# A change to a kernel

A Trainium2 kernel in raw Bass. Each change is traced through the code before it is run; then its result is given, and at the end why.

## The inputs

From the reference program:

~~~python
kernel_name = 'mk_prb_d1_jaxref_r4_b26716'
_drawn_inputs = setup_inputs
def setup_inputs(seed: int=0):
    np.random.seed(seed)
    _w = jnp.asarray
    def _L0_attn_setup():
        import jax, jax.numpy as jnp
        import numpy as np
        import math
        D_MODEL = 512
        NUM_HEADS = 16
        HEAD_DIM = D_MODEL // NUM_HEADS
        key = jax.random.key(seed)
        k_x, k_wqkv, k_bqkv, k_wo, k_bo = jax.random.split(key, 5)
        B, S = (2, 512)
        scale = 1.0 / math.sqrt(D_MODEL)
        return {'x': jax.random.normal(k_x, (B, S, D_MODEL), dtype=jnp.float32), 'w_qkv': jax.random.normal(k_wqkv, (3 * D_MODEL, D_MODEL), dtype=jnp.float32) * scale, 'b_qkv': jax.random.normal(k_bqkv, (3 * D_MODEL,), dtype=jnp.float32) * 0.01, 'w_out': jax.random.normal(k_wo, (D_MODEL, D_MODEL), dtype=jnp.float32) * scale, 'b_out': jax.random.normal(k_bo, (D_MODEL,), dtype=jnp.float32) * 0.01}
    _L0_attn_in = _L0_attn_setup()
    def _L0_ffn_setup():
        import jax, jax.numpy as jnp
        import numpy as np
        HIDDEN = 512
        INTER = 1408
        B, S = (2, 512)
        def _ternary(key, shape):
            return jax.random.randint(key, shape, -1, 2).astype(jnp.float32)
        key = jax.random.key(seed)
        ks = jax.random.split(key, 7)
        x = jax.random.normal(ks[0], (B, S, HIDDEN), dtype=jnp.float32)
        gate_w = _ternary(ks[1], (INTER, HIDDEN))
        up_w = _ternary(ks[2], (INTER, HIDDEN))
        down_w = _ternary(ks[3], (HIDDEN, INTER))
        gate_s = jax.random.uniform(ks[4], (INTER,), minval=0.01, maxval=0.1, dtype=jnp.float32)
        up_s = jax.random.uniform(ks[5], (INTER,), minval=0.01, maxval=0.1, dtype=jnp.float32)
        down_s = jax.random.uniform(ks[6], (HIDDEN,), minval=0.01, maxval=0.1, dtype=jnp.float32)
        return {'x': x, 'gate_w': gate_w, 'up_w': up_w, 'down_w': down_w, 'gate_s': gate_s, 'up_s': up_s, 'down_s': down_s}
    _L0_ffn_in = _L0_ffn_setup()
    _d = {'L0_attn_x': _L0_attn_in['x'], 'L0_attn_w_qkv': _L0_attn_in['w_qkv'], 'L0_attn_b_qkv': _L0_attn_in['b_qkv'], 'L0_attn_w_out': _L0_attn_in['w_out'], 'L0_attn_b_out': _L0_attn_in['b_out'], 'L0_ffn_gate_w': _L0_ffn_in['gate_w'], 'L0_ffn_up_w': _L0_ffn_in['up_w'], 'L0_ffn_down_w': _L0_ffn_in['down_w'], 'L0_ffn_gate_s': _L0_ffn_in['gate_s'], 'L0_ffn_up_s': _L0_ffn_in['up_s'], 'L0_ffn_down_s': _L0_ffn_in['down_s']}
    _x0 = _d['L0_attn_x']
    _d['L0_attn_x'] = jax.random.normal(jax.random.fold_in(jax.random.key(seed), 1), (16, 512, 512), dtype=_x0.dtype)
    del _x0
    return _d
def setup_inputs(seed=0):
    import zlib
    import numpy as np
    out = dict(_drawn_inputs(seed))
    spreads = {}
    factors = {'L0_attn_b_qkv': 8.0, 'L0_attn_b_out': 8.0}
    for name, (base, spread) in spreads.items():
        noise = np.random.default_rng([zlib.crc32(name.encode()), seed]).standard_normal(out[name].shape)
        drawn = base * np.exp(spread * noise) if base else spread * noise
        out[name] = jnp.asarray(drawn.astype(out[name].dtype))
    for name, factor in factors.items():
        out[name] = (out[name] * factor).astype(out[name].dtype)
    return out
~~~

## The kernel

This version passes the check below. Parts that the changes do not touch are left out, as marked.

~~~python
from collections import Counter
from contextlib import ExitStack
import concourse.bass as bass
from concourse import mybir
ACT = mybir.ActivationFunctionType
ALU = mybir.AluOpType
AX = mybir.AxisListType
BF16 = mybir.dt.bfloat16
F16 = mybir.dt.float16
F32 = mybir.dt.float32
I32 = mybir.dt.int32
MAX = bass.bass_isa.ReduceOp.max
D = 512
NB = 16
NH = 16
F = 1408
NI = F // 128
# ... lines 18 to 20 left out
NW = 4
NS = 4
POW2 = 0x7F800000
PASSES = ((0, 0), (0, 1), (1, 0))
# ... lines 25 to 33 stand in the diff
    "max": (265, 400, 540, 670), "exp": (350, 455, 570, 680), "ph": (290, 400, 505, 612), "pl": (260, 390, 535, 662),
# ... lines 35 to 43 stand in the diff
           "ffl": 4000, "tr": 3000, "pk": 5500, "yl": 2900, "ys": 3000, "pt": 2700}
AT = 17000
UNIT = 1795
PV_LATE = 13000
LEAD = 20000
EARLY = 8000
# ... lines 50 to 55 stand in the diff
PE_BIAS = ("pe", "mm", ("bias",), 3)
QUEUED = {"wqk32": 1300, "ffl": 900, "pk": 3900, "tr": 1300, "pt": 2000, "bias_o": 1500, "scale_d": 1500}
# ... lines 58 to 60 left out
def cell_units(c):
    G, c = divmod(c, len(CELLS))
# ... lines 63 to 68 left out
class Plan:
# ... lines 70 to 72 left out
        self.before = {}
        self.held = [None] * NW
        self.gu_units = {}
# ... lines 76 to 79 left out
        self.free = dict.fromkeys(self.order, 0)
        self.halves = []
        self.units = []
        self.last = {}
# ... lines 84 to 99 left out
        if step in ("ffw", "ffd"):
            return t[k[0] >= 8]
        if step in ("wqk_hi", "wqk_lo"):
            return t[k[1]]
        if step in ("max", "exp", "ph", "pl"):
            return t[ORDER[k[0] % 16][0]]
        return t
    def add(self, due, engine, step, *after):
        self.waiting[engine, *step] = [due, {a for a in after if a}, 0]
# ... lines 109 to 118 left out
        due, _, at = self.waiting[key]
        self.ready[key[0]].append((due, at, key))
    def lay_out(self):
        for key, (_, after, _) in self.waiting.items():
# ... lines 123 to 125 left out
        for key, (_, after, _) in list(self.waiting.items()):
# ... lines 127 to 159 left out
    def emptied(self, bank):
        item = self.held[bank]
# ... lines 162 to 168 stand in the diff
        engine, step, *k = key
        item = self.begins(key)
        if item:
            bank = min(range(NW), key=self.emptied)
            self.banks[item] = bank
# ... lines 174 to 180 stand in the diff
        nominal = self.nominal(engine, step, *k)
        if step in SHARED.get(engine, ()):
            now = max(now, self.port)
            self.port = now + nominal
        self.free[engine] = now + nominal
# ... lines 186 to 193 left out
    def item(self, due, *item, after=()):
        kind, *k = item
        n, cost = MATMULS[kind]
        before = [("turn", *self.last[kind])] if kind in self.last else []
# ... lines 198 to 204 stand in the diff
                late.append(("dve", "wv_lo", m // 3))
            elif kind == "bias":
                late.append(("sp", "wo32", m))
            elif kind == "red" and m:
                late.append(("dve", "mid", *k))
            self.add(due + 0.01 * m, "pe", ("mm", item, m), *late)
        self.last[kind] = "pe", "mm", item, n - 1
        return self.last[kind], due + n * cost
    def chain(self, due, engine, step, *after):
        kind = engine, step[0]
        before = [("turn", *self.last[kind])] if kind in self.last else []
        self.last[kind] = (engine, *step)
        self.add(due, engine, step, *before, *after)
    def query_key(self, due, b, g, w):
        G = 4 * b + g
        mm, end = self.item(due, "qk", b, g, w, after=[self.transposed(4 * b + t) for t in range(4)] + [("sp", "pk", G - 1)] * (G > 1))
        free = [("sp", "pk", G - 1)] if G else []
# ... lines 222 to 226 left out
    def transposed(self, n):
        return ("sp", "tr", n) if n >= 4 else ("dve", "xTl", n)
    def largest(self, due, name, *after):
        self.item(due, "red", name, after=after)
        self.add(due, "dve", ("mid", name), ("pe", "mm", ("red", name), 0))
        return "pe", "mm", ("red", name), 1
    def value(self, due, b, t):
        free = [("pe", "pv", 4 * b - 1)] if b else []
        mm, end = self.item(due, "v", b, t, after=[self.transposed(4 * b + t)] + free)
        self.add(end - EARLY, "act", ("vh", b, t), mm)
        self.add(end - EARLY, "dve", ("vl", b, t), ("act", "vh", b, t))
    def output(self, due, b, t):
        n = 4 * b + t
        mm, end = self.item(due, "o", b, t, after=[("dve", "ol", 4 * b + 3), ("dve", "wo_lo", 3), ("pool", "ya", n)])
        self.add(end - EARLY, "dve", ("yf", b, t), mm, ("pool", "ya", n))
        self.add(end + 1500, "sp", ("ys", n), ("dve", "yf", b, t))
# ... lines 243 to 264 stand in the diff
    def normal(self, due, n):
        b = n // 4
# ... lines 267 to 272 left out
        if b == 0:
            mm, _ = self.item(due + 2500, "tx", n, after=[("dve", "nrm0", n), ("pool", "ident")])
            self.chain(due + 3000, "act", ("xTh", n), mm)
            self.chain(due + 3500, "dve", ("xTl", n), ("act", "xTh", n))
            return
# ... lines 278 to 284 stand in the diff
    def scores(self, u):
        G = u // 16
        due = AT + UNIT * u - LEAD + self.late(u)
        c = cell(u)
        units = cell_units(c)
        free = [("dve", "pl", cell_units(c - NS)[-1])] if c >= NS else []
# ... lines 291 to 297 left out
        for v in units:
            i, h = ORDER[v % 16]
            before = G - 2 if i == 3 else G - 1
            free = [("sp", "pt", before, i)] if before >= 0 else [("pe", "chk", i ^ 1)] * (i >= 2) if G == 0 else [PE_BIAS, ("pe", "chk", 4)]
            self.chain(due + 2000, "act", ("ph", v), ("dve", "rc2", u), *free)
        for v in units:
# ... lines 304 to 310 stand in the diff
        due = AT + UNIT * 16 * (G + 1) + PV_LATE + self.late(16 * G + 15)
        self.chain(due, "pe", ("pv", G), *(("sp", "pt", G, i) for i in range(4)), *(("dve", "vl", b, t) for t in range(4)))
        free = [("pe", "chk", n) for n in (7, 13, 14)] if G == 0 else [("pe", "mm", ("o", b - 1, 3), 11)] if G >= 5 and g else []
        self.chain(due, "act", ("oh", G), ("pe", "pv", G), *free)
        self.chain(due, "dve", ("ol", G), ("act", "oh", G))
    def start(self):
# ... lines 317 to 326 left out
        for half in range(2):
            for n in range(8):
# ... lines 329 to 394 stand in the diff
            spent += cost
# ... lines 396 to 403 left out
        for G in range(4 * b, 4 * b + 4):
# ... lines 405 to 411 left out
def sp_buffer(step, n=0, *k):
# ... lines 413 to 423 left out
        item, m = k
# ... lines 425 to 431 left out
        for step in steps:
# ... lines 433 to 436 left out
class Waits:
    def __init__(self, engine, sem):
        self.engine, self.sem, self.passed = engine, sem, {}
    def wait_ge(self, name, value):
        if value > self.passed.get(name, 0):
            self.passed[name] = value
            self.engine.wait_ge(self.sem[name], value)
def block_kernel(nc, x, w_qkvT, b_qkv, w_outT, b_out, gateT, upT, downT, gate_s, up_s, down_s, out):
# ... lines 445 to 451 stand in the diff
    xhl = [sb(f"xhl{i}", [128, 2, D], F16) for i in range(2)]
    xT = [sb(f"xT{i}", [128, 8, 512], F16) for i in range(2)]
    QK = [sb(f"QK{i}", [128, 4, 2, 512], F16) for i in range(2)]
    V = sb("V", [128, 4, 2, D], F16)
    PL = [sb(f"PL{i}", [128, 1024 * (i + 1)], F16) for i in range(4)]
# ... lines 457 to 464 stand in the diff
    scale_d = sb("scale_d", [128, D], F32)
    small = sb("small", [128, 256], F32)
    ident = sb("ident", [128, 128], F32)
# ... lines 468 to 473 stand in the diff
    PLv = [p[:, :].rearrange("p (j h k) -> p j h k", h=8, k=128) for p in (*PL, PL3)]
# ... lines 475 to 482 left out
    rstd = col(4)
# ... lines 484 to 487 left out
    bq = col(12)
    bqs = col(8)
    gs = col(NI)
    us = col(NI)
    gs2 = col(NI)
    gus = col(NI)
# ... lines 494 to 497 left out
    mxo = col(8)
    largest = col(1)
# ... lines 500 to 504 left out
    flag = col(3)
# ... lines 506 to 510 left out
    bnd = col(2)
# ... lines 512 to 524 stand in the diff
        return (ff_stage[n][:, part], Wgu[:, n // 4, n % 4, part]) if n < 8 else (dn_stage[n - 8], Wdn[:, n - 8, :])
# ... lines 526 to 542 left out
    sem = {name: ctx.enter_context(nc.semaphore(name.replace(" ", "_"))) for name in dict.fromkeys(name for name, _ in at.values())}
    for name in ("pool set", "dve set"):
        sem[name] = ctx.enter_context(nc.semaphore(name.replace(" ", "_")))
    def done(engine, *step):
        return at[engine, *step]
    def tile(item):
        return psW[plan.banks[item]]
    def bank_emptied(item):
        return done(*evacuation(plan.before[item]))
    def transposed(n):
        return done("sp", "tr", n) if n >= 4 else done("dve", "xTl", n)
# ... lines 554 to 565 left out
    with nc.Block() as block:
        @block.sync
        def _(e):
# ... lines 569 to 571 left out
            for step, *k in plan.order["sp"]:
                n = k[0] if k else 0
                if step == "x":
                    if n >= 6:
                        sp.wait_ge(*done("pool", "xl", n - 2))
                    elif n >= 4:
                        sp.wait_ge(*done("pe", "chk", n + 13))
                    load(x_tile(n)[:, :], x[128 * n:128 * (n + 1), :], step, n)
                elif step == "wqk32":
                    load(Wqk32[n], w_qkvT[128 * n:128 * (n + 1), 0:1024], step, n)
# ... lines 582 to 590 stand in the diff
                elif step == "gs":
# ... lines 592 to 598 left out
                elif step == "ffl":
# ... lines 600 to 602 left out
                    else:
                        m = n - 8
                        if m < 4:
                            sp.wait_ge(*done("pe", "tx", m))
                        load(ff_src(n)[0], downT[128 * m:128 * (m + 1), :], step, *k)
                elif step == "tr":
# ... lines 609 to 618 stand in the diff
                    b, g = divmod(n, 4)
                    sp.wait_ge(*done("dve", "ql", b, g, 0))
                    sp.wait_ge(*done("dve", "ql", b, g, 1))
# ... lines 622 to 628 left out
                elif step == "pt":
                    i = k[1]
                    sp.wait_ge(*done("dve", "pl", 16 * n + ORDER.index((i, 3))))
                    if n:
                        sp.wait_ge(*done("pe", "pv", n - 1))
                    else:
                        sp.wait_ge(*done("pe", "chk", 12))
                        for s in range(2):
# ... lines 637 to 645 stand in the diff
                elif step == "yl":
                    if n >= 4:
                        sp.wait_ge(*done("sp", "ys", n - 4))
                    else:
                        sp.wait_ge(*done("pe", "chk", 8 + n))
# ... lines 651 to 670 left out
                    e.sem_inc(r_step["sp"], 1)
                    e.dma_start(out[bass.ds(i * 128, 128), :], y[0][:, :]).then_inc(r_sem["store"], 16)
                    e.wait_ge(r_sem["store"], i * 16 + 16)
                    e.sem_inc(r_step["sp"], 1)
                    e.sem_inc(r_step["sp"], 1)
        @block.tensor
        def _(e):
            pe = Waits(e, sem)
            def items_matmul(item, k):
# ... lines 680 to 699 left out
                elif kind == "o":
                    b, t = key
                    g, (wl, xl) = k // 3, PASSES[k % 3]
                    if k == 0:
                        for n in range(4):
                            pe.wait_ge(*done("dve", "wo_lo", n))
# ... lines 706 to 729 stand in the diff
                n = item[1]
                if c == 0:
                    pe.wait_ge(*done("dve", "nrm0", n))
                    pe.wait_ge(*done("pool", "ident"))
# ... lines 734 to 738 left out
            def largest_of(item, k):
                name, ps = item[1], tile(item)
# ... lines 741 to 779 left out
                psV = tile(("pv", G))
# ... lines 781 to 801 left out
                    mm = e.matmul(tile(("bias",))[:, :], bvb[:, c, :], Wo32[c], start=(c == 0), stop=(c == 3))
# ... lines 803 to 833 left out
        def _(e):
# ... lines 835 to 863 left out
            for step, *k in plan.order["dve"]:
# ... lines 865 to 884 left out
                    e.tensor_tensor(to[:, 4:8, :], tile(("tx", n))[:, :].rearrange("p (c t) -> p c t", c=4), to[:, 0:4, :], op=ALU.subtract).then_inc(
                        sem["dve xTl"], 1)
# ... lines 887 to 889 left out
                    land(e.tensor_reduce(largest[0:cols, :], tile(("red", n))[0:cols, 0:128], axis=AX.X, op=ALU.max))
# ... lines 891 to 902 left out
                    land(e.tensor_copy(mxa, tile(("red", "qk"))[:, 128:134]))
# ... lines 904 to 921 left out
                    root_scale(slice(2, 3), tile(("red", "v"))[:, 128:129], 1.1 * 2.0 ** 29, 2.0 ** 15, step)
# ... lines 923 to 930 left out
                    root_scale(slice(3, 4), tile(("red", "o"))[:, 128:129], 1.1 * 2.0 ** 20, 2.0 ** 14, step)
# ... lines 932 to 939 left out
                    e.tensor_tensor(bias_o[:, :], tile(("bias",))[:, :], bias_o[:, :], op=ALU.add).then_inc(sem["dve bias"], 1)
# ... lines 941 to 963 left out
                    absmax(flag[:, 0:1], tile(("chk",))[:, 0:128]).then_inc(sem["dve flag"], 1)
# ... lines 965 to 968 left out
                    land(e.tensor_copy(flaga, tile(("red", "flag"))[:, 128:131]))
# ... lines 970 to 979 left out
                    e.scalar_tensor_tensor(stg[:, 2 * which + 1, :], tile(("qk", *k))[:, :], bias, stg[:, 2 * which, :], op0=ALU.add, op1=ALU.subtract).then_inc(
                        sem["dve ql"], 1)
# ... lines 982 to 985 left out
                elif step == "yf":
# ... lines 987 to 989 left out
                    e.scalar_tensor_tensor(y[t][:, :], tile(("o", *k))[:, :], s_out, y[t][:, :], op0=ALU.mult, op1=ALU.add).then_inc(sem["dve yf"], 1)
                elif step == "yt":
                    b, t = k
                    dve.wait_ge(*done("pe", "dn", b, t))
                    if b or t:
                        dve.wait_ge(*done("pool", "ya", 4 * b + t - 1))
                    else:
                        dve.wait_ge(*done("dve", "flag2"))
                        for s in range(2):
# ... lines 999 to 1014 stand in the diff
                    dve.wait_ge(*done("pe", "sn", cell_units(cell(u))[-1]))
                    dve.wait_ge(*done("pool", "mask"))
# ... lines 1017 to 1036 left out
                    e.scalar_tensor_tensor(oT[:, n % 5, 1, :], tile(("pv", n))[:, :], 2.0 ** -14, oT[:, n % 5, 0, :], op0=ALU.mult, op1=ALU.subtract).then_inc(
                        sem["dve ol"], 1)
# ... lines 1039 to 1043 left out
                e.tensor_tensor(gus, us, gs2, op=ALU.mult).then_inc(r_sem["gus"], 1)
                e.wait_ge(r_sem["gus"], 1)
# ... lines 1046 to 1074 left out
        def _(e):
# ... lines 1076 to 1078 left out
            def squares(src, to, step, unused):
                e.activation(unused.bitcast(BF16), src, ACT.Square, scale=2.0 ** -20, accum_out=to).then_inc(sem["act " + step], 1)
            for step, *k in plan.order["act"]:
# ... lines 1082 to 1089 left out
                elif step == "v_part":
                    act.wait_ge(*done("sp", "wv32", n))
                    squares(Wv32[n], mxo[:, n:n + 1], step, PL[1][:, 512 * n:512 * (n + 1)])
                elif step == "qk_part":
                    c, s = k
                    act.wait_ge(*done("sp", "wqk32", c))
# ... lines 1096 to 1107 stand in the diff
                elif step == "wqk_hi":
                    s, rest, c = k
                    act.wait_ge(*done("dve", "qk_scales"))
                    split_hi(s, Wqkv[0][:, c, wqk_part(s, rest)], Wqk32[c][:, wqk_part(s, rest)], step)
                elif step == "wv_hi":
                    act.wait_ge(*done("dve", "v_scales"))
# ... lines 1114 to 1119 stand in the diff
                    act.wait_ge(*done("pe", "qk", b, g, which))
                    act.wait_ge(*done("dve", "qk_small"))
                    if 4 * b + g:
                        act.wait_ge(*done("sp", "pk", 4 * b + g - 1))
                    e.activation(stg[:, 2 * which, :], tile(("qk", *k))[:, :], ACT.Identity, bias=bqs[:, 4 * which + g:4 * which + g + 1]).then_inc(
                        sem["act qh"], 1)
                elif step == "vh":
                    b, t = k
                    act.wait_ge(*done("pe", "v", b, t))
                    if b:
                        act.wait_ge(*done("pe", "pv", 4 * b - 1))
# ... lines 1131 to 1151 stand in the diff
                    s = s_tile(u)
# ... lines 1153 to 1155 left out
                elif step == "ph":
# ... lines 1157 to 1161 left out
                    elif n // 16 == 1:
                        act.wait_ge(*done("pe", "chk", 4))
                        act.wait_ge(*done("pe", "bias"))
# ... lines 1165 to 1170 stand in the diff
                    b, g = divmod(n, 4)
                    act.wait_ge(*done("pe", "pv", n))
# ... lines 1173 to 1178 left out
                    e.activation(oT[:, n % 5, 0, :], tile(("pv", n))[:, :], ACT.Copy, scale=2.0 ** -14).then_inc(sem["act oh"], 1)
# ... lines 1180 to 1193 left out
        def _(e):
# ... lines 1195 to 1200 left out
            for step, *k in plan.order["pool"]:
# ... lines 1202 to 1229 left out
                elif step == "xl":
                    pool.wait_ge(*done("act", "xh", n))
                    e.tensor_tensor(xhl_tile(n)[:, 1, :], x_tile(n)[:, :], xhl_tile(n)[:, 0, :], op=ALU.subtract).then_inc(sem["pool xl"], 1)
                elif step == "ffd":
                    src, dst = ff_src(n, HALVES[k[1]])
# ... lines 1235 to 1241 stand in the diff
                    t = n % 4
                    pool.wait_ge(*done("dve", "yt", *divmod(n, 4)))
                    pool.wait_ge(*done("pool", "yb", n))
                    e.tensor_tensor(y[t][:, :], y[t][:, :], y_t, op=ALU.add).then_inc(sem["pool ya"], 1)
# ... lines 1246 to 1264 left out
def kernel(L0_attn_x, L0_attn_w_qkv, L0_attn_b_qkv, L0_attn_w_out, L0_attn_b_out, L0_ffn_gate_w, L0_ffn_up_w, L0_ffn_down_w,
# ... lines 1266 to 1274 left out
    given = {
        "x": a(L0_attn_x).reshape(NB * 512, D), "w_qkvT": qkv_order(a(L0_attn_w_qkv)).T, "b_qkv": qkv_order(a(L0_attn_b_qkv)).reshape(12, 128).T,
        "w_outT": a(L0_attn_w_out).T, "b_out": a(L0_attn_b_out).reshape(1, D), "gateT": a(L0_ffn_gate_w).T,
# ... lines 1278 to 1284 stand in the diff
        assert arrays[f"in_{name}"].shape == shape
        args.append(nc.dram_tensor(f"in_{name}", shape, F32, kind="ExternalInput").ap())
    args.append(nc.dram_tensor("out_0", (NB * 512, D), F32, kind="ExternalOutput").ap())
# ... lines 1288 to 1290 left out
~~~

## The check

Each version is built for the chip and then run in the instruction-level simulator with its race detector on. The run must end, and the outputs must be finite and agree with the reference within bounds. A version can fail by a data race, a semaphore race, a deadlock, NaN or inf, wrong values, a read of memory that it has not written, or a refusal by the build. The simulator fills memory that was never written with NaN and refuses most reads of bytes that still belong to an earlier tile.

## Change 1, to the kernel above

~~~diff
--- before.py
+++ after.py
@@ -25,9 +25,9 @@
 CELLS = [[(3, 0)], [(3, 1)], [(1, 0), (1, 1)], [(3, 2)], [(3, 3)], [(1, 2), (1, 3)]] + [[(2, h), (0, h)] for h in range(4)]
 ORDER = [unit for cell in CELLS for unit in cell]
 CELL_OF = [c for c, cell in enumerate(CELLS) for _ in cell]
-EVACUATED = {"qk": "ql", "v": "vl", "o": "yf", "gu": "gate", "dn": "yt", "pv": "ol", "bias": "bias", "tx": "xTl", "chk": "flag"}
+EVACUATED = {"qk": "ql", "v": "vl", "o": "yf", "ga": "gate", "up": "up", "dn": "yt", "pv": "ol", "bias": "bias", "tx": "xTl", "chk": "flag"}
 SCALED = {"v": "v_scales", "qk": "qk_scales", "o": "o_scales", "flag": "flag2"}
-MATMULS = {"qk": (12, 216), "v": (12, 216), "o": (12, 216), "gu": (16, 109), "dn": (22, 216), "bias": (4, 856), "tx": (4, 270), "red": (2, 150)}
+MATMULS = {"qk": (12, 216), "v": (12, 216), "o": (12, 216), "ga": (8, 216), "up": (8, 216), "dn": (22, 216), "bias": (4, 856), "tx": (4, 270), "red": (2, 150)}
 HALVES = (slice(0, 768), slice(768, 1408))
 WIDE = (128, 256, 384, 512)
 TIMES = {
@@ -35,9 +35,9 @@
     "stats": 605, "aggr": 85, "nrm": 2080, "nrm0": 500, "spread_bv": 1000, "qk_part": 720, "qk_max": 450, "qk_scales": 2100, "qk_small": 650, "wqk_lo": (270, 600),
     "v_part": 720, "v_max": 100, "v_scales": 1500, "wv_lo": 670, "o_part": 720, "o_max": 100, "o_scales": 1700, "wo_lo": 670, "mid": 550, "xTl": 670, "xTh": 600,
     "bias": 600, "ff_scales": 2100, "ffw": (500, 350), "flag": 950, "flag2": 1900, "ql": 665, "vl": 600, "yf": 650,
-    "yt": 605, "up": 330, "gate": 390, "rc": 85, "rc2": 85, "ol": 600, "xh": 520, "wqk_hi": (290, 505), "wv_hi": 610, "wo_hi": 610,
-    "qh": 580, "vh": 480, "th": 370, "hh": 308, "oh": 500, "ident": 1500, "mask": 1300, "rstd": 830, "xl": 1115, "ffd": (1480, 1110),
-    "hl": 640, "ya": 1230, "yb": 1700, "x": 500, "wqk32": 480, "wv32": 480, "wo32": 480, "bq": 480, "gs": 480, "us": 480,
+    "yt": 605, "up": 650, "gate": 610, "rc": 85, "rc2": 85, "ol": 600, "xh": 520, "wqk_hi": (290, 505), "wv_hi": 610, "wo_hi": 610,
+    "qh": 580, "vh": 480, "th": 585, "hh": 520, "oh": 500, "ident": 1500, "mask": 1300, "rstd": 830, "xl": 1115, "ffd": (1480, 1110),
+    "hl": 1150, "ya": 1230, "yb": 1700, "x": 500, "wqk32": 480, "wv32": 480, "wo32": 480, "bq": 480, "gs": 480, "us": 480,
     "bias_o": 480, "scale_d": 480, "ffl": 480, "tr": 1350, "pk": 2000, "yl": 550, "ys": 600, "pv": 1750,
 }
 LANDING = {"x": 2900, "wqk32": 3500, "wv32": 2900, "wo32": 2900, "bq": 3000, "gs": 3000, "us": 3000, "bias_o": 4500, "scale_d": 4500,
@@ -50,6 +50,12 @@
 REST = 4000
 LATE = 25000
 LATE_UNITS = 160
+WO_AT = 60000
+WO_DUE = 80000
+BEFORE_PK = 4
+FFW_DN = 65000
+CHK = 40000
+CHK_STEP = 3000
 NEVER = 1e15
 SPARE = 100
 SHARED = {"dve": ("nrm0", "ffw", "wqk_lo", "wv_lo", "wo_lo"), "pool": ("nrm", "xl", "hl", "ya", "yb", "ffd")}
@@ -162,7 +168,7 @@
         return self.ended.get(evacuation(item), NEVER) + SPARE if item else 0
     def bank_free(self, item):
         t = min(self.emptied(bank) for bank in range(NW))
-        if item[0] == "gu" and len(self.gu_units) >= 3:
+        if item[0] == "ga" and len(self.gu_units) >= 3:
             t = max(t, self.ended.get(("pool", "hl", *self.halves[len(self.gu_units) - 3]), NEVER) - 800)
         return t
     def take(self, key, now):
@@ -174,7 +180,7 @@
             if self.held[bank]:
                 self.before[item] = self.held[bank]
             self.held[bank] = item
-            if item[0] == "gu":
+            if item[0] == "ga":
                 self.gu_units[item[1:]] = len(self.gu_units)
                 self.halves.append(item[1:])
         self.order[engine].append((step, *k))
@@ -198,7 +204,7 @@
         for m in range(n):
             late = [("turn", "pe", "mm", item, m - 1)] if m else [*before, *after]
             if kind == "dn":
-                late.append(("pool", "hl", k[0], k[1] // 2, m // 2))
+                late.append(("pool", "hl", k[0], m // 2))
             elif kind == "qk":
                 late.append(("dve", "wqk_lo", k[2], int(k[1] > 0), m // 3))
             elif kind == "v":
@@ -243,22 +249,24 @@
         if b + 1 < NB:
             self.add(end + 6000, "sp", ("yl", n + 4), ("sp", "ys", n))
             self.add(end + 12000, "pool", ("yb", n + 4), ("sp", "yl", n + 4), ("dve", "bias"))
-    def gate_up(self, due, b, hf, m):
-        k = b, hf, m
-        full = [("pe", "mm", ("dn", b, 1), 12)] if hf else [("pe", "mm", ("dn", b - 1, 3), 12)] if b else []
-        mm, end = self.item(due, "gu", *k, after=[("dve", "ffw", n, int(m >= 6)) for n in range(8)] + [self.transposed(4 * b + 2 * hf + t) for t in range(2)] + full)
+    def gate_up(self, due, b, m):
+        k = b, m
+        x_there = [self.transposed(4 * b + t) for t in range(4)]
+        full = [("pe", "mm", ("dn", b - 1, 3), 12)] if b else []
+        first, middle = self.item(due, "ga", *k, after=[("dve", "ffw", n, int(m >= 6)) for n in range(4)] + x_there + full)
+        second, end = self.item(middle, "up", *k, after=[("dve", "ffw", n, int(m >= 6)) for n in range(4, 8)] + [first])
         unit = len(self.units)
         self.units.append(k)
         free = [("pool", "hl", *self.units[unit - 3])] if unit >= 3 else []
-        self.add(end - EARLY, "act", ("th", *k), mm, ("dve", "ff_scales"), *free)
-        self.add(end - EARLY, "dve", ("up", *k), ("act", "th", *k))
-        self.add(end - EARLY, "dve", ("gate", *k), ("dve", "up", *k), ("dve", "ff_scales"))
-        empty = [("pe", "mm", ("dn", b, 1), 21)] if hf else [("pe", "mm", ("dn", b - 1, 3), 21)] if b else [("pe", "chk", 0), ("pe", "chk", 1)]
-        self.add(end, "act", ("hh", *k), ("dve", "gate", *k), *empty)
+        self.add(middle - EARLY, "act", ("th", *k), first, ("dve", "ff_scales"), *free)
+        self.add(middle - EARLY, "dve", ("gate", *k), ("act", "th", *k))
+        self.add(end - EARLY, "dve", ("up", *k), ("dve", "gate", *k), second, ("dve", "ff_scales"))
+        empty = [("pe", "mm", ("dn", b - 1, 3), 21)] if b else [("pe", "chk", 0)] if m >= 8 else []
+        self.add(end, "act", ("hh", *k), ("dve", "up", *k), *empty)
         self.chain(end + 500, "pool", ("hl", *k), ("act", "hh", *k))
     def down(self, due, b, t):
         n = 4 * b + t
-        mm, end = self.item(due, "dn", b, t, after=[("dve", "ffw", m, 0) for m in range(8, 19)] + [("pe", "mm", ("red", "flag"), 1)] * (n == 0) + [("turn", "pe", "mm", ("gu", b, t // 2, NI - 1), 15)])
+        mm, end = self.item(due, "dn", b, t, after=[("dve", "ffw", m, 0) for m in range(8, 19)] + [("pe", "mm", ("red", "flag"), 1)] * (n == 0) + [("turn", "pe", "mm", ("up", b, NI - 1), 7)])
         free = [("pool", "ya", n - 1)] if n else [("dve", "flag2"), *(("dve", "wqk_lo", s, r, 1) for s in range(2) for r in range(2))]
         self.chain(end - 600, "dve", ("yt", b, t), mm, *free)
         self.chain(end, "pool", ("ya", n), ("dve", "yt", b, t), ("pool", "yb", n))
@@ -278,7 +286,7 @@
         free = [("sp", "tr", n - 2)] if n >= 6 else [("dve", "wv_lo", n - 2)]
         self.chain(due + 3000, "act", ("xh", n), ("pool", "nrm", n), *free)
         self.chain(due + 4000, "pool", ("xl", n), ("act", "xh", n))
-        free = [("pe", "mm", ("gu", b - 2, 1, NI - 1), 15)] if b >= 2 else [("pe", "chk", 6), ("pe", "chk", 15)]
+        free = [("pe", "mm", ("up", b - 2, NI - 1), 7)] if b >= 2 else [PE_BIAS, ("dve", "wo_lo", 3)]
         self.chain(due + 6000, "sp", ("tr", n), ("pool", "xl", n), *free)
     def late(self, u):
         return max(0, LATE * (1 - u / LATE_UNITS))
@@ -304,7 +312,7 @@
             i, h = ORDER[v % 16]
             self.chain(due + 2600, "dve", ("pl", v), ("act", "ph", u))
             if h == 3:
-                free = [("pe", "pv", G - 1)] if G else [("pe", "chk", 12), *(("dve", "wqk_lo", s, 1, 3) for s in range(2)), ("dve", "wv_lo", 1), ("dve", "wo_lo", 3), PE_BIAS]
+                free = [("pe", "pv", G - 1)] if G else [("pe", "chk", 12), *(("dve", "wqk_lo", s, 1, 3) for s in range(2)), ("dve", "wv_lo", 1)]
                 self.chain(due + 3000, "sp", ("pt", G, i), ("dve", "pl", v), *free)
     def values(self, G):
         b, g = divmod(G, 4)
@@ -329,66 +337,68 @@
                 self.add(30 + 10 * half + n, "sp", ("ffl", n, half))
         for n in range(8, 19):
             free = [("pe", "mm", ("tx", n - 8), 3)] if n < 12 else []
+            free += [("turn", "sp", "pk", 0)] * (n - 8 >= BEFORE_PK)
             self.add(42 + n, "sp", ("ffl", n, 0), *free)
-        self.add(70, "sp", ("bias_o",))
-        self.add(71, "sp", ("scale_d",))
+        self.add(70, "sp", ("bias_o",), ("turn", "sp", "pk", 0))
+        self.add(71, "sp", ("scale_d",), ("turn", "sp", "pk", 0))
         for c in range(4):
-            self.add(80 + c, "sp", ("wo32", c), *(("dve", "wqk_lo", s, r, 2 + c // 2) for s in range(2) for r in range(2)))
+            self.add(WO_AT + c, "sp", ("wo32", c), ("pe", "chk", 6))
         for c in range(4):
             self.chain(5000 + 600 * c, "act", ("v_part", c), ("sp", "wv32", c))
             for s in range(2):
                 self.chain(11000 + 1200 * c, "act", ("qk_part", c, s), ("sp", "wqk32", c))
-            self.chain(48000 + c, "act", ("o_part", c), ("sp", "wo32", c), *(("dve", "wqk_lo", s, r, 1) for s in range(2) for r in range(2)))
+            self.chain(WO_DUE - 3000 + c, "act", ("o_part", c), ("sp", "wo32", c))
         self.add(7000, "dve", ("v_max",), ("act", "v_part", 3))
         self.add(9000, "dve", ("v_scales",), self.largest(7000, "v", ("dve", "v_max"), ("pool", "ident")))
         self.add(16000, "dve", ("qk_max",), ("act", "qk_part", 3, 1), ("sp", "bq"), ("sp", "gs"), ("sp", "us"))
         self.add(17000, "dve", ("qk_scales",), self.largest(16000, "qk", ("dve", "qk_max")))
         self.add(20000, "dve", ("qk_small",), ("dve", "qk_scales"))
         self.add(26000, "dve", ("ff_scales",), ("dve", "qk_scales"))
-        self.add(48500, "dve", ("o_max",), ("act", "o_part", 3))
-        self.add(49500, "dve", ("o_scales",), self.largest(49000, "o", ("dve", "o_max")), ("dve", "v_scales"))
+        self.add(WO_DUE - 2000, "dve", ("o_max",), ("act", "o_part", 3))
+        self.add(WO_DUE - 1000, "dve", ("o_scales",), self.largest(WO_DUE - 1500, "o", ("dve", "o_max")), ("dve", "v_scales"))
         for c in range(4):
             self.chain(12000 + c, "act", ("wv_hi", c), ("dve", "v_scales"))
             self.chain(12000 + c, "dve", ("wv_lo", c), ("act", "wv_hi", c))
-            self.chain(50000 + c, "act", ("wo_hi", c), ("dve", "o_scales"))
-            self.chain(50000 + c, "dve", ("wo_lo", c), ("act", "wo_hi", c))
+            self.chain(WO_DUE + 2000 * c, "act", ("wo_hi", c), ("dve", "o_scales"), ("pe", "chk", 1), ("pe", "chk", 15))
+            self.chain(WO_DUE + 2000 * c, "dve", ("wo_lo", c), ("act", "wo_hi", c))
         for k, (s, rest) in enumerate(((0, 0), (1, 0), (0, 1), (1, 1))):
             for c in range(4):
                 due = 19000 + 1000 * k + 300 * c + REST * rest
                 self.chain(due, "act", ("wqk_hi", s, rest, c), ("dve", "qk_scales"))
                 self.chain(due, "dve", ("wqk_lo", s, rest, c), ("act", "wqk_hi", s, rest, c))
-        checks = {0: 34000, 1: 35000, 2: 38000, 3: 40000, 12: 42000, 8: 43000, 9: 44000, 10: 45000, 11: 46000, 5: 47000, 16: 48000, 4: 50000, 7: 52000, 13: 54000,
-                  14: 55000, 6: 56000, 15: 58000, 17: 59000, 18: 60000}
+        checks = {n: CHK + CHK_STEP * k for k, n in enumerate((2, 3, 0, 5, 4, 1, 7, 6))}
+        checks |= {n: FFW_DN + 4000 + 800 * k for k, n in enumerate((12, 16, 13, 14, 15, 8, 9, 10, 11, 17, 18))}
         for n in range(19):
             for half in range(2 if n < 8 else 1):
-                due = 22000 + 600 * n + 8000 * half if n < 8 else 38000 + 500 * (n - 8)
+                due = 22000 + 600 * n + 8000 * half if n < 8 else FFW_DN + 500 * (n - 8)
                 self.add(due, "dve", ("ffw", n, half), ("sp", "ffl", n, half))
                 self.add(checks[n] + half, "pool", ("ffd", n, half), ("dve", "ffw", n, half), ("dve", "ffw", 7, 1))
         for n in sorted(checks, key=checks.get):
             self.chain(checks[n] + 4000, "pe", ("chk", n), *(("pool", "ffd", n, half) for half in range(2 if n < 8 else 1)))
         for c in range(4):
-            self.add(52000 + c, "sp", ("yl", c), ("pe", "chk", 8 + c))
-            self.add(56000 + c, "pool", ("yb", c), ("sp", "yl", c), ("dve", "bias"))
+            self.add(WO_DUE + c, "sp", ("yl", c), ("pe", "chk", 8 + c))
+            self.add(WO_DUE + 5000 + c, "pool", ("yb", c), ("sp", "yl", c), ("dve", "bias"))
         self.add(20000, "pool", ("spread_bv",), ("sp", "bq"))
-        self.item(50000, "bias", after=[("pool", "spread_bv")])
-        self.add(52000, "dve", ("bias",), PE_BIAS, ("sp", "bias_o"), ("sp", "scale_d"))
+        self.item(WO_DUE, "bias", after=[("pool", "spread_bv")])
+        self.add(WO_DUE + 2000, "dve", ("bias",), PE_BIAS, ("sp", "bias_o"), ("sp", "scale_d"))
         self.add(66000, "dve", ("flag",), ("pe", "chk", max(checks, key=checks.get)), ("dve", "ffw", 0, 0), ("dve", "ffw", 4, 0))
         self.add(67000, "dve", ("flag2",), self.largest(67000, "flag", ("dve", "flag")), ("dve", "bias"), ("dve", "ff_scales"), ("sp", "scale_d"))
     def batch(self, b):
         begin = AT + 64 * UNIT * b
-        gus = [(self.gate_up, hf, m) for hf in range(2) for m in range(NI)]
+        gus = [(self.gate_up, m) for m in range(NI)]
         vs, dns = ([(f, t) for t in range(4)] for f in (self.value, self.down))
         os_ = [(self.output, t) for t in range(4)] if b else []
         def qk(g):
             return [(self.query_key, g, w) for w in range(2)]
+        after = [qk(g) if b + 1 < NB else [] for g in (4, 5)]
         if b:
-            seq = qk(2) + gus[0:4] + vs[0:2] + gus[4:5] + vs[2:4] + qk(3)
-            for k in range(6):
-                seq += gus[5 + k:6 + k] + os_[k - 1:k] * (k > 0)
+            seq = qk(2) + gus[0:2] + vs[0:2] + gus[2:3] + vs[2:4] + qk(3)
+            for k in range(3):
+                seq += gus[3 + k:4 + k] + os_[k:k + 1]
+            seq += after[0] + gus[6:7] + os_[3:4] + gus[7:11] + after[1] + dns
         else:
-            seq = vs + qk(0) + gus[0:4] + qk(1) + gus[4:8] + qk(2) + gus[8:11] + qk(3)
-        seq += (qk(4) if b + 1 < NB else []) + dns[0:2] + gus[11:17] + (qk(5) if b + 1 < NB else []) + gus[17:22] + dns[2:4]
-        costs = [(12 * 216, 12 * 216, 12 * 216, 16 * 109, 22 * 216)[(self.query_key, self.value, self.output, self.gate_up, self.down).index(s[0])] for s in seq]
+            seq = vs + qk(0) + gus[0:2] + qk(1) + gus[2:4] + qk(2) + gus[4:6] + qk(3) + gus[6:8] + after[0] + gus[8:11] + after[1] + dns
+        costs = [(12 * 216, 12 * 216, 12 * 216, 16 * 216, 22 * 216)[(self.query_key, self.value, self.output, self.gate_up, self.down).index(s[0])] for s in seq]
         total, spent = sum(costs) if b else 64 * UNIT / 1.05, 0
         for (add, *k), cost in zip(seq, costs):
             due = begin + 64 * UNIT * spent / total
@@ -445,7 +455,7 @@
     ctx = ExitStack()
     sb = lambda name, shape, dt: ctx.enter_context(nc.sbuf_tensor(name, shape, dt))
     Wqkv = [sb(f"Wqkv{i}", [128, 4, 3 * D], F16) for i in range(2)]
-    Wout = [sb(f"Wout{i}", [128, 4, D], F16) for i in range(2)]
+    Wo = sb("Wo", [128, 2, 4, D], F16)
     Wgu = sb("Wgu", [128, 2, 4, F], F16)
     Wdn = sb("Wdn", [128, NI, D], F16)
     xin = [sb(f"xin{i}", [128, D], F32) for i in range(2)]
@@ -457,8 +467,8 @@
     PL3 = sb("PL3b", [128, 4096], F16)
     PT = sb("PT", [128, 13, 8, 128], F16)
     oT = sb("oT", [128, 5, 2, 512], F16)
-    hdn = sb("hdn", [128, NI, 2, 256], F16)
-    act_t = [sb(f"act_t{i}", [128, 256], F32) for i in range(3)]
+    hdn = sb("hdn", [128, NI, 2, 512], F16)
+    act_t = [sb(f"act_t{i}", [128, 512], F32) for i in range(3)]
     y = [sb(f"y{i}", [128, D], F32) for i in range(4)]
     mask = sb("mask", [128, 512], F32)
     bias_o = sb("bias_o", [128, D], F32)
@@ -468,6 +478,7 @@
     ones = sb("ones", [128, 128], F32)
     psW = [ctx.enter_context(nc.psum_tensor(f"psW{i}", [128, 512], F32)) for i in range(NW)]
     psS = [ctx.enter_context(nc.psum_tensor(f"psS{i}", [128, 512], F32)) for i in range(NS)]
+    Wout = [Wo[:, i, :, :] for i in range(2)]
     PTf = PT[:, :, :, :].rearrange("p s h q -> p (s h q)")
     stg = PTf[:, 1024:3072].rearrange("p (k q) -> p k q", k=4)
     y_t = PTf[:, 5120:6144].bitcast(F32)
@@ -512,13 +523,14 @@
     Wqk32 = [PTf[:, 1024 * (3 + 2 * c):1024 * (5 + 2 * c)].bitcast(F32) for c in range(4)]
     Wv32 = [PTf[:, 1024 * (11 + c):1024 * (12 + c)].bitcast(F32) for c in range(2)]
     Wv32 += [xhl[c][:, :, :].rearrange("p l f -> p (l f)").bitcast(F32) for c in range(2)]
-    Wo32 = [PTf[:, 1024 * (7 + c):1024 * (8 + c)].bitcast(F32) for c in range(4)]
     hdnf = hdn[:, :, :, :].rearrange("p i l t -> p (i l t)")
     xT1f = xT[1][:, :, :].rearrange("p c t -> p (c t)")
     QK1f = QK[1][:, :, :, :].rearrange("p h s t -> p (h s t)")
+    Wo32 = [xT1f[:, 1024 * c:1024 * (c + 1)].bitcast(F32) for c in range(4)]
+    Wof = Wo[:, :, :, :].rearrange("p l c e -> p (l c e)")
     oTf = oT[:, :, :, :].rearrange("p g l t -> p (g l t)")
-    ff_stage = [hdnf[:, 0:2 * F], hdnf[:, 2 * F:4 * F], PL[3][:, 0:2 * F], PL[2][:, 0:2 * F], PL3[:, 1024:1024 + 2 * F], QK1f[:, 0:2 * F], xT1f[:, 0:2 * F], oTf[:, 0:2 * F]]
-    dn_stage = [PTf[:, 0:1024], oTf[:, 2 * F:2 * F + 1024], oTf[:, 2 * F + 1024:2 * F + 2048], xT1f[:, 2 * F:2 * F + 1024], QK1f[:, 2 * F:2 * F + 1024]]
+    ff_stage = [hdnf[:, 6 * F:8 * F], Wof[:, 0:2 * F], PL[3][:, 0:2 * F], PL[2][:, 0:2 * F], PL3[:, 1024:1024 + 2 * F], QK1f[:, 0:2 * F], xT1f[:, 0:2 * F], oTf[:, 0:2 * F]]
+    dn_stage = [PTf[:, 0:1024], oTf[:, 2 * F:2 * F + 1024], oTf[:, 2 * F + 1024:2 * F + 2048], Wof[:, 2 * F:2 * F + 1024], QK1f[:, 2 * F:2 * F + 1024]]
     ff_stage, dn_stage = [f.bitcast(F32) for f in ff_stage], [d.bitcast(F32) for d in dn_stage]
     dn_stage = [*(t[:, :] for t in y), *dn_stage, *(t[:, :] for t in xin)]
     def ff_src(n, part=slice(0, F)):
@@ -582,9 +594,7 @@
                 elif step == "wv32":
                     load(Wv32[n], w_qkvT[128 * n:128 * (n + 1), 1024:1536], step, n)
                 elif step == "wo32":
-                    for s in range(2):
-                        for rest in range(2):
-                            sp.wait_ge(*done("dve", "wqk_lo", s, rest, 2 + n // 2))
+                    sp.wait_ge(*done("pe", "chk", 6))
                     load(Wo32[n], w_outT[128 * n:128 * (n + 1), :], step, n)
                 elif step == "bq":
                     load(bq, b_qkv, step)
@@ -609,10 +619,11 @@
                     b, t = divmod(n, 4)
                     sp.wait_ge(*done("pool", "xl", n))
                     if b >= 2:
-                        sp.wait_ge(*done("pe", "gu", b - 2, 1, NI - 1))
+                        sp.wait_ge(*done("pe", "up", b - 2, NI - 1))
                     else:
-                        sp.wait_ge(*done("pe", "chk", 6))
-                        sp.wait_ge(*done("pe", "chk", 15))
+                        for c in range(4):
+                            sp.wait_ge(*done("dve", "wo_lo", c))
+                        sp.wait_ge(*done("pe", "bias"))
                     e.dma_start_transpose(xT[b % 2][:, :, 128 * t:128 * (t + 1)], xhl_tile(n).rearrange("p l f -> p (l f)")).then_inc(
                         sem[sp_buffer(step, n)], 16)
                 elif step == "pk":
@@ -637,9 +648,6 @@
                             sp.wait_ge(*done("dve", "wqk_lo", s, 1, 3))
                         for c in range(2):
                             sp.wait_ge(*done("dve", "wv_lo", c))
-                        for c in range(4):
-                            sp.wait_ge(*done("dve", "wo_lo", c))
-                        sp.wait_ge(*done("pe", "bias"))
                     src = (*PL, PL3)[pl_tile(n, i)]
                     e.dma_start_transpose(PT[:, 3 * i:4 * i + 1, :, :].rearrange("p s h q -> p (s h) q"), src[:, :]).then_inc(
                         sem[sp_buffer(step, *k)], 16)
@@ -706,24 +714,23 @@
                         for n in range(4):
                             pe.wait_ge(*done("dve", "ol", 4 * b + n))
                     mm = e.matmul(ps[:, :], oT[:, (4 * b + g) % 5, xl, 128 * t:128 * (t + 1)], Wout[wl][:, g, :], start=(k == 0), stop=last)
-                elif kind == "gu":
-                    b, hf, m = key
-                    up, c, xl = k // 8, k // 2 % 4, k % 2
+                elif kind in ("ga", "up"):
+                    b, m = key
+                    up, c, xl = int(kind == "up"), k // 2, k % 2
                     if k == 0:
-                        for n in range(8):
+                        for n in range(4 * up, 4 * up + 4):
                             pe.wait_ge(*done("dve", "ffw", n, int(m >= 6)))
-                        for t in range(2):
-                            pe.wait_ge(*transposed(4 * b + 2 * hf + t))
-                    mm = e.matmul(ps[:, 256 * up:256 * (up + 1)], Wgu[:, up, c, 128 * m:128 * (m + 1)], xT[b % 2][:, 4 * xl + c, 256 * hf:256 * (hf + 1)],
-                                  start=(k % 8 == 0), stop=(k % 8 == 7))
+                        for t in range(4):
+                            pe.wait_ge(*transposed(4 * b + t))
+                    mm = e.matmul(ps[:, :], Wgu[:, up, c, 128 * m:128 * (m + 1)], xT[b % 2][:, 4 * xl + c, :], start=(k == 0), stop=last)
                 else:
                     b, t = key
                     m, xl = k // 2, k % 2
                     if k == 0:
                         for n in range(8, 19):
                             pe.wait_ge(*done("dve", "ffw", n, 0))
-                    pe.wait_ge(*done("pool", "hl", b, t // 2, m))
-                    mm = e.matmul(ps[:, :], hdn[:, m, xl, 128 * (t % 2):128 * (t % 2 + 1)], Wdn[:, m, :], start=(k == 0), stop=last)
+                    pe.wait_ge(*done("pool", "hl", b, m))
+                    mm = e.matmul(ps[:, :], hdn[:, m, xl, 128 * t:128 * (t + 1)], Wdn[:, m, :], start=(k == 0), stop=last)
                 if last:
                     mm.then_inc(sem[f"pe {kind}"], 1)
             def transpose_x(item, c):
@@ -999,16 +1006,17 @@
                             for rest in range(2):
                                 dve.wait_ge(*done("dve", "wqk_lo", s, rest, 1))
                     e.tensor_tensor(y_t, tile(("dn", *k))[:, :], scale_d[:, :], op=ALU.mult).then_inc(sem["dve yt"], 1)
-                elif step == "up":
+                elif step == "gate":
                     A = act_t[plan.gu_units[tuple(k)] % 3][:, :]
                     dve.wait_ge(*done("act", "th", *k))
-                    e.scalar_tensor_tensor(A, A, 1.0, tile(("gu", *k))[:, 256:512], op0=ALU.add, op1=ALU.mult).then_inc(sem["dve up"], 1)
-                elif step == "gate":
-                    m = k[2]
+                    e.scalar_tensor_tensor(A, A, 1.0, tile(("ga", *k))[:, :], op0=ALU.add, op1=ALU.mult).then_inc(sem["dve gate"], 1)
+                elif step == "up":
+                    m = k[1]
                     A = act_t[plan.gu_units[tuple(k)] % 3][:, :]
-                    dve.wait_ge(*done("dve", "up", *k))
+                    dve.wait_ge(*done("pe", "up", *k))
+                    dve.wait_ge(*done("dve", "gate", *k))
                     dve.wait_ge(*done("dve", "ff_scales"))
-                    e.scalar_tensor_tensor(A, tile(("gu", *k))[:, 0:256], gus[:, m:m + 1], A, op0=ALU.mult, op1=ALU.mult).then_inc(sem["dve gate"], 1)
+                    e.scalar_tensor_tensor(A, tile(("up", *k))[:, :], gus[:, m:m + 1], A, op0=ALU.mult, op1=ALU.mult).then_inc(sem["dve up"], 1)
                 elif step == "max":
                     u = n
                     s = s_tile(u)
@@ -1096,12 +1104,9 @@
                     squares(Wqk32[c][:, 512 * s:512 * (s + 1)], mxc[:, 2 * c + s:2 * c + s + 1], step, QK[0][:, c, s, :])
                 elif step == "o_part":
                     act.wait_ge(*done("sp", "wo32", n))
-                    for s in range(2):
-                        for rest in range(2):
-                            act.wait_ge(*done("dve", "wqk_lo", s, rest, 1))
                     if n >= 2:
                         act.wait_ge(*done("act", "o_part", n - 2))
-                    squares(Wo32[n], mxo[:, 4 + n:5 + n], step, PTf[:, 6144 + 512 * (n % 2):6656 + 512 * (n % 2)])
+                    squares(Wo32[n], mxo[:, 4 + n:5 + n], step, PL[0][:, 512 * (n % 2):512 * (n % 2 + 1)])
                 elif step == "xTh":
                     act.wait_ge(*done("pe", "tx", n))
                     e.activation(xT[0][:, 0:4, 128 * n:128 * (n + 1)], tile(("tx", n))[:, :].rearrange("p (c t) -> p c t", c=4), ACT.Copy).then_inc(sem["act xTh"], 1)
@@ -1114,6 +1119,8 @@
                     split_hi(2, Wqkv[0][:, n, 1024:1536], Wv32[n], step)
                 elif step == "wo_hi":
                     act.wait_ge(*done("dve", "o_scales"))
+                    act.wait_ge(*done("pe", "chk", 1))
+                    act.wait_ge(*done("pe", "chk", 15))
                     split_hi(3, Wout[0][:, n, :], Wo32[n], step)
                 elif step == "qh":
                     b, g, which = k
@@ -1131,21 +1138,18 @@
                     e.activation(V[:, t, 0, :], tile(("v", *k))[:, :], ACT.Copy).then_inc(sem["act vh"], 1)
                 elif step == "th":
                     unit = plan.gu_units[tuple(k)]
-                    act.wait_ge(*done("pe", "gu", *k))
+                    act.wait_ge(*done("pe", "ga", *k))
                     act.wait_ge(*done("dve", "ff_scales"))
                     if unit >= 3:
                         act.wait_ge(*done("pool", "hl", *gu_of[unit - 3]))
-                    e.activation(act_t[unit % 3][:, :], tile(("gu", *k))[:, 0:256], ACT.Tanh, scale=gs2[:, k[2]:k[2] + 1]).then_inc(sem["act th"], 1)
+                    e.activation(act_t[unit % 3][:, :], tile(("ga", *k))[:, :], ACT.Tanh, scale=gs2[:, k[1]:k[1] + 1]).then_inc(sem["act th"], 1)
                 elif step == "hh":
-                    b, hf, m = k
-                    if hf:
-                        act.wait_ge(*done("pe", "dn", b, 1))
-                    elif b:
+                    b, m = k
+                    if b:
                         act.wait_ge(*done("pe", "dn", b - 1, 3))
-                    else:
+                    elif m >= 8:
                         act.wait_ge(*done("pe", "chk", 0))
-                        act.wait_ge(*done("pe", "chk", 1))
-                    act.wait_ge(*done("dve", "gate", *k))
+                    act.wait_ge(*done("dve", "up", *k))
                     e.activation(hdn[:, m, 0, :], act_t[plan.gu_units[tuple(k)] % 3][:, :], ACT.Copy).then_inc(sem["act hh"], 1)
                 elif step == "exp":
                     u = n
@@ -1165,6 +1169,7 @@
                     elif i >= 2:
                         act.wait_ge(*done("pe", "chk", i ^ 1))
                     act.wait_ge(*done("act", "v_part", 3))
+                    act.wait_ge(*done("act", "o_part", 3))
                     e.activation(PLv[pl_tile(n // 16, i)][:, :, 2 * h, :], p_blocks(n), ACT.Copy, scale=rinv[:, n % 16:n % 16 + 1]).then_inc(
                         sem["act ph"], 1)
                 elif step == "oh":
@@ -1235,7 +1240,7 @@
                     pool.wait_ge(*done("dve", "ffw", *k))
                     e.tensor_tensor(src, src, dst, op=ALU.subtract).then_inc(sem["pool ffd"], 1)
                 elif step == "hl":
-                    m = k[2]
+                    m = k[1]
                     pool.wait_ge(*done("act", "hh", *k))
                     e.tensor_tensor(hdn[:, m, 1, :], act_t[plan.gu_units[tuple(k)] % 3][:, :], hdn[:, m, 0, :], op=ALU.subtract).then_inc(sem["pool hl"], 1)
                 elif step == "ya":
@@ -1278,7 +1283,7 @@
         "upT": a(L0_ffn_up_w).T, "downT": a(L0_ffn_down_w).T, "gate_s": a(L0_ffn_gate_s).reshape(NI, 128).T,
         "up_s": a(L0_ffn_up_s).reshape(NI, 128).T, "down_s": a(L0_ffn_down_s).reshape(1, D),
     }
-    nc = bacc.Bacc("TRN2", target_bir_lowering=False, num_devices=1)
+    nc = bacc.Bacc("TRN2", target_bir_lowering=False, num_devices=1, dynamic_dma_scratch_size=1024)
     arrays, args = {}, []
     for name, shape in _SHAPES:
         arrays[f"in_{name}"] = np.ascontiguousarray(given[name])
~~~

### Trace

1. The hunks in order.
 - Tables: "gu" splits into "ga" (evacuated by "gate") and "up" (evacuated by "up"), 8 matmuls each; times change; `WO_AT`, `WO_DUE`, `BEFORE_PK`, `FFW_DN`, `CHK` and `CHK_STEP` are new.
 - Plan: keys lose `hf`; "dn" depends on `("pool","hl",k[0],m//2)`.
 - `gate_up`, `down` and "tr" get new dependencies; "pt" loses wo_lo and bias.
 - `start`: wo32 after chk 6, o_part at 77000, wo_hi after chk 1 and chk 15, new check order.
 - `batch`: new sequence.
 - Buffers: `Wo` replaces two `Wout`; `hdn` becomes 512 wide; `act_t` becomes 512 wide.
 - Staging: `Wo32` moves into `xT[1]`, stages 0, 1 and 15 move to `hdn`/`Wo`.
 - SP: wo32, tr and pt waits change.
 - PE: full-bank ga/up matmuls. DVE: gate, then up.
 - ACT: o_part scratch moves to `PL[0]`; wo_hi gains waits; th and hh are reindexed; ph waits on o_part 3.
 - Pool: hl index. Build: DMA scratch becomes 1024.

2. Space. `hdn` goes from 11·2·256·2 = 11264 B to 22528 B per partition, and `act_t` from 3072 to 6144 B. Growth is 14336 B. `Wo` is 2·4·512·2 = 8192 B, the two old tensors together. The scratch falls from the 16 KiB the Trainium skill's SBUF page gives for the carveout to 1024 B, freeing 15360 B. The growth is below the release, so the sum does not get worse.

3. Is stage 0 in bounds, and does hh keep off it? `hdnf` holds 11·1024 = 11264 elements, which is 8F; `hdnf[:, 6*F:8*F]` is 8448 to 11264. Trip m=7 of hh/hl ends at 8192, and m=8 starts there and overlaps. The wait `elif m >= 8: act.wait_ge(*done("pe", "chk", 0))` covers m=8..10, and hl follows hh. Closed.

4. Stages 1 and 15 in `Wo`. `Wof[:, 0:2816]` and `[2816:3840]` fit in 4096 and are disjoint. The writers of `Wout` are wo_hi, which now waits for chk 1 and chk 15, and wo_lo, which the plan puts after wo_hi. Closed by those two waits.

5. `Wo32` in `xT[1]`: four pieces of 1024 elements fill 8·512 = 4096. Stage 6 covers 0 to 2816, and `sp.wait_ge(*done("pe", "chk", 6))` precedes each load. The next writer, tr for n=4..7, waits on all four wo_lo and on bias, the last readers; o_part precedes through o_scales. The bias operand's own wait is in left-out lines.

6. Waits removed from pt: wo_lo and bias. They guarded `Wo32` inside `PTf`; nothing of w_out remains there, and o_part's scratch left it too. The remaining occupants keep their waits: chk 12, wqk_lo, wv_lo. No loss seen.

7. PSUM. `tile(("ga", ...))` is [128, 512] F32, one 2 KiB bank, and each group has `start=(k == 0)` in its own bank. th reads ga, gate waits for th and reads ga, so "gate" is a sound evacuation mark. up waits on `done("pe", "up", *k)` before reading its bank, and its in-place read of A is preceded by the wait on gate. Each DVE operation has one PSUM input. Legal.

8. hdn reuse. dn(b,t) waits on hl(b,m) at each k; the first trip is m=0 and the last is m=10, with slice 128·t up to 512. hh for b≥1 waits on `dn(b-1, 3)`. Closed.

9. The new wait in ph: `act.wait_ge(*done("act", "o_part", 3))`. Both steps run on ACT's single stream, emitted by `for step, *k in plan.order["act"]`. Question: does the plan always place o_part 3 before the first ph? The plan's edge for ph is `self.chain(due + 2000, "act", ("ph", v), ("dve", "rc2", u), *free)`. `free` for G=0 is `[("pe", "chk", i ^ 1)] * (i >= 2)`. No o_part appears, and no hunk adds one. `chain` links only steps of the same name, so ph chains to ph, and o_part to o_part.

10. So the order rests on layout times. The first unit is `(3, 0)`: due = 17000 + 0 − 20000 + 25000 = 22000, so ph is due at 24000, with free chk 2. Chk 2 is the first check: ffd due at 40000, the PE step at 44000. For o_part: `self.chain(WO_DUE - 3000 + c, ...)` is due at 77000, after wo32 (due 60000), itself after chk 6. Chk 6 is the last of `(2, 3, 0, 5, 4, 1, 7, 6)`: ffd due 61000, PE due 65000.

11. Could due times be only priorities, so that chk 6 comes early? Every ffd waits for `("dve", "ffw", 7, 1)`, and the eight tiles cost 8·2·1480 = 23680 ns on Pool. The chk steps are chained, so chk 6 trails chk 2 by about 21 µs of Pool work. Then comes the wo32 landing of 2900 ns and four squares of 720 ns. ph(0) needs only chk 2 and its scores. Batch 0 puts `qk(0)` immediately after `vs`, so scores of unit 0 come well before. Even with both ready together, due 24000 beats 77000.

12. Does some hidden edge delay ph(0)? The chain feeding rc2 is partly in left-out lines, but nothing printed links it to chk 6, wo32 or o_part. pt(0) needs chk 12 (73000 + 4000), which holds back PT only; ph(0) precedes pt.

13. Consequence: `plan.order["act"]` has ph(0) ahead of o_part 3. ACT's sequencer stops on the o_part count of 4, which only instructions later in ACT's own stream can raise. The older line for `v_part, 3` is harmless because v_part is due near 5000. ACT never continues; DVE, SP and PE then starve.

14. Is a race met earlier? Before ph(0) the run touches staging, first splits, qk and scores; steps 3 and 4 found stages 0, 1 and 15 covered. The `PL[0]` scratch is written only by o_part, which is never reached.

15. Weighing: the one defect found is the self-wait of step 9. It does not depend on runtime timing, since the order is fixed at layout; the residual doubt is the unseen part of `lay_out`. The forecast is a hang: ACT waits on its own later o_part.

Verdict before the run: it deadlocks (chance of passing: 14 in 100).

### Result

The version deadlocked.

~~~text
DeadlockException: Deadlock detected!
simulate(): machine quiescent with 58 timeline(s) still parked — deadlock:
  core 0 I-106: parked on SemWait { wait: SyncWait { sync_type: semaphore, id: 167, ant_name: Some("pe_chk"), wait_mode: sem_ge_imm, wait_value: Some(8), wait_reg: None }, receive_overhead_ns: 0 }
  core 0 I-15574: parked on SemWait { wait: SyncWait { sync_type: semaphore, id: 213, ant_name: Some("act_ph"), wait_mode: sem_ge_imm, wait_value: Some(1), wait_reg: None }, receive_overhead_ns: 7 }
  core 0 I-1863: parked on SemWait { wait: SyncWait { sync_type: semaphore, id: 193, ant_name: Some("dve_pl"), wait_mode: sem_ge_imm, wait_value: Some(1), wait_reg: None }, receive_overhead_ns: 29 }
[cut]
~~~

## Why change 1 failed

Another version passed the same check. Against the failing version:

~~~diff
--- before.py
+++ after.py
@@ -267,7 +267,7 @@
     def down(self, due, b, t):
         n = 4 * b + t
         mm, end = self.item(due, "dn", b, t, after=[("dve", "ffw", m, 0) for m in range(8, 19)] + [("pe", "mm", ("red", "flag"), 1)] * (n == 0) + [("turn", "pe", "mm", ("up", b, NI - 1), 7)])
-        free = [("pool", "ya", n - 1)] if n else [("dve", "flag2"), *(("dve", "wqk_lo", s, r, 1) for s in range(2) for r in range(2))]
+        free = [("pool", "ya", n - 1)] if n else [("dve", "flag2"), ("act", "o_part", 3)]
         self.chain(end - 600, "dve", ("yt", b, t), mm, *free)
         self.chain(end, "pool", ("ya", n), ("dve", "yt", b, t), ("pool", "yb", n))
     def normal(self, due, n):
@@ -347,7 +347,7 @@
             self.chain(5000 + 600 * c, "act", ("v_part", c), ("sp", "wv32", c))
             for s in range(2):
                 self.chain(11000 + 1200 * c, "act", ("qk_part", c, s), ("sp", "wqk32", c))
-            self.chain(WO_DUE - 3000 + c, "act", ("o_part", c), ("sp", "wo32", c))
+            self.chain(WO_DUE - 3000 + c, "act", ("o_part", c), *(("dve", "wqk_lo", s, r, 1) for s in range(2) for r in range(2)), ("sp", "wo32", c))
         self.add(7000, "dve", ("v_max",), ("act", "v_part", 3))
         self.add(9000, "dve", ("v_scales",), self.largest(7000, "v", ("dve", "v_max"), ("pool", "ident")))
         self.add(16000, "dve", ("qk_max",), ("act", "qk_part", 3, 1), ("sp", "bq"), ("sp", "gs"), ("sp", "us"))
@@ -1002,9 +1002,7 @@
                         dve.wait_ge(*done("pool", "ya", 4 * b + t - 1))
                     else:
                         dve.wait_ge(*done("dve", "flag2"))
-                        for s in range(2):
-                            for rest in range(2):
-                                dve.wait_ge(*done("dve", "wqk_lo", s, rest, 1))
+                        dve.wait_ge(*done("act", "o_part", 3))
                     e.tensor_tensor(y_t, tile(("dn", *k))[:, :], scale_d[:, :], op=ALU.mult).then_inc(sem["dve yt"], 1)
                 elif step == "gate":
                     A = act_t[plan.gu_units[tuple(k)] % 3][:, :]
@@ -1104,9 +1102,12 @@
                     squares(Wqk32[c][:, 512 * s:512 * (s + 1)], mxc[:, 2 * c + s:2 * c + s + 1], step, QK[0][:, c, s, :])
                 elif step == "o_part":
                     act.wait_ge(*done("sp", "wo32", n))
+                    for s in range(2):
+                        for rest in range(2):
+                            act.wait_ge(*done("dve", "wqk_lo", s, rest, 1))
                     if n >= 2:
                         act.wait_ge(*done("act", "o_part", n - 2))
-                    squares(Wo32[n], mxo[:, 4 + n:5 + n], step, PL[0][:, 512 * (n % 2):512 * (n % 2 + 1)])
+                    squares(Wo32[n], mxo[:, 4 + n:5 + n], step, PTf[:, 5120 + 512 * (n % 2):5632 + 512 * (n % 2)])
                 elif step == "xTh":
                     act.wait_ge(*done("pe", "tx", n))
                     e.activation(xT[0][:, 0:4, 128 * n:128 * (n + 1)], tile(("tx", n))[:, :].rearrange("p (c t) -> p c t", c=4), ACT.Copy).then_inc(sem["act xTh"], 1)
@@ -1169,7 +1170,6 @@
                     elif i >= 2:
                         act.wait_ge(*done("pe", "chk", i ^ 1))
                     act.wait_ge(*done("act", "v_part", 3))
-                    act.wait_ge(*done("act", "o_part", 3))
                     e.activation(PLv[pl_tile(n // 16, i)][:, :, 2 * h, :], p_blocks(n), ACT.Copy, scale=rinv[:, n % 16:n % 16 + 1]).then_inc(
                         sem["act ph"], 1)
                 elif step == "oh":
~~~

The cause is the added line in ph, `act.wait_ge(*done("act", "o_part", 3))`. It guards `PL[0]`, the new scratch of o_part, but the plan's edges for ph name no o_part. The plan therefore orders ACT by readiness and due times: ph of unit 0 is due at 24000, o_part at 77000. ACT runs one in-order stream, so it waits for an increment that its own later instructions must make.

The message fits. `act_ph` >= 1 is likely pl of unit 0. `dve_pl` >= 1 is likely PE's scores of cell 4, whose plan edge is pl of `cell_units(c - NS)[-1]`, the single unit of cell 0. With PE stopped, chk 6, eighth in the check order, never comes. `pe_chk` >= 8 is then likely SP's wo32 load, which o_part needs. ACT's own parked line is in the cut part.

The repair deletes the ph wait and moves the scratch to `PTf` 5120 to 6144. Those bytes lie in `Wqk32[1]`, so o_part waits for its wqk_lo readers; they are also `y_t`, so yt waits for o_part 3, in plan and code. No pt transpose writes that slot. This cures the fault.

The rule comes from the code's stream order. A chip would hang too: the Trainium skill's hang page lists unsatisfiable semaphore waits as a cause (not run).

The trace in hindsight. The forecast was right. Steps 9, 10 and 13 decided it: no o_part edge, 24000 against 77000, a self-wait on ACT. Step 12's "chk 12 (73000 + 4000)" is false: its ffd is due at 65000 + 4000 = 69000 and its PE step at 73000. Step 11's "needs only chk 2 and its scores" is false: the plan also names rc2, and the code waits on v_part 3. Step 14's "written only by o_part" is false: ph writes through `PLv`, which includes `PL[0]`, the reason for the added wait. None of these changes the outcome. Step 15's doubt about the left-out part of `lay_out` is settled by the deadlock. Step 5 left the bias operand's wait, in unseen lines, open.

To carry over. When a wait is added to one step of a planned engine stream for another step of the same engine, check that the plan holds the same edge, or that due times certainly put the awaited step first.
